# A change to a kernel

A Trainium2 kernel in raw Bass. Each change is traced through the code before it is run; then its result is given, and at the end why.

## The inputs

From the reference program:

~~~python
kernel_name = 'mk_adj_preln_d2_adj_r2_16781a'
_drawn_inputs = setup_inputs
def setup_inputs(seed: int=0):
    np.random.seed(seed)
    _w = jnp.asarray
    def _rec_inputs():
        import jax
        import jax.numpy as jnp
        _gk = jax.random.key(seed)
        x = -0.0002928 + 1 * jax.random.normal(jax.random.fold_in(_gk, 1), (4096, 256), jnp.float32)
        _a = jax.random.bernoulli(jax.random.fold_in(_gk, 2), 0.000976562, (4096, 4096))
        _af = _a.astype(jnp.float32)
        adj = _af
        return (x, adj)
    x, adj = _rec_inputs()
    def _L0_gnn_setup():
        import jax, jax.numpy as jnp
        import numpy as np
        N = 4096
        D_IN = 256
        D_OUT = 256
        NEG_BIG = -9000000000000000.0
        key = jax.random.key(seed)
        kx, ka, kw, kb, kn, ke = jax.random.split(key, 6)
        x = jax.random.normal(kx, (N, D_IN), dtype=jnp.float32)
        adj = (jax.random.uniform(ka, (N, N)) > 0.9).astype(jnp.float32)
        stdv = 1.0 / np.sqrt(D_OUT)
        weight = jax.random.uniform(kw, (D_IN, D_OUT), minval=-stdv, maxval=stdv, dtype=jnp.float32)
        bias = jax.random.uniform(kb, (D_OUT,), minval=-stdv, maxval=stdv, dtype=jnp.float32)
        node_w = jax.random.uniform(kn, (D_IN, 1), minval=-1.0, maxval=1.0, dtype=jnp.float32)
        stdv_e = 1.0 / np.sqrt(D_IN)
        edge_w = jax.random.uniform(ke, (D_IN, D_IN), minval=-stdv_e, maxval=stdv_e, dtype=jnp.float32)
        return {'x': x, 'adj': adj, 'weight': weight, 'bias': bias, 'node_w': node_w, 'edge_w': edge_w}
    _L0_gnn_all = _L0_gnn_setup()
    _L0_gnn_in = {k: v for k, v in _L0_gnn_all.items() if k in ('weight', 'bias', 'node_w', 'edge_w')}
    del _L0_gnn_all
    def _L1_gnn_setup():
        import jax, jax.numpy as jnp
        import numpy as np
        N = 4096
        DIN = 256
        DOUT = 256
        key = jax.random.key(seed)
        k1, k2, k3 = jax.random.split(key, 3)
        H_in = jax.random.normal(k1, (N, DIN), dtype=jnp.float32)
        u = jax.random.uniform(k2, (N, N), dtype=jnp.float32)
        upper = (u < 0.005).astype(jnp.float32)
        upper = jnp.triu(upper, k=1)
        A = upper + upper.T
        limit = np.sqrt(6.0 / (DIN + DOUT)).astype(np.float32)
        W = jax.random.uniform(k3, (DIN, DOUT), dtype=jnp.float32, minval=-limit, maxval=limit)
        return {'H_in': H_in, 'A': A, 'W': W}
    _L1_gnn_all = _L1_gnn_setup()
    _L1_gnn_in = {k: v for k, v in _L1_gnn_all.items() if k in ('W',)}
    del _L1_gnn_all
    return {'x': x, 'adj': adj, 'L0_gnn_weight': _L0_gnn_in['weight'], 'L0_gnn_bias': _L0_gnn_in['bias'], 'L0_gnn_node_w': _L0_gnn_in['node_w'], 'L0_gnn_edge_w': _L0_gnn_in['edge_w'], 'L1_gnn_W': _L1_gnn_in['W']}
def setup_inputs(seed=0):
    import zlib
    import numpy as np
    out = dict(_drawn_inputs(seed))
    spreads = {}
    factors = {'L0_gnn_weight': 8.0, 'L0_gnn_node_w': 8.0, 'L0_gnn_edge_w': 8.0}
    for name, (base, spread) in spreads.items():
        noise = np.random.default_rng([zlib.crc32(name.encode()), seed]).standard_normal(out[name].shape)
        drawn = base * np.exp(spread * noise) if base else spread * noise
        out[name] = jnp.asarray(drawn.astype(out[name].dtype))
    for name, factor in factors.items():
        out[name] = (out[name] * factor).astype(out[name].dtype)
    return out
~~~

## The kernel

This version passes the check below. Parts that the changes do not touch are left out, as marked.

~~~python
from contextlib import ExitStack
import concourse.bass as bass
from concourse import mybir
F32 = mybir.dt.float32
BF16 = mybir.dt.bfloat16
I32 = mybir.dt.int32
U32 = mybir.dt.uint32
ALU = mybir.AluOpType
ACT = mybir.ActivationFunctionType
AX = mybir.AxisListType
P = 128
N = 4096
D = 256
T = N // P
KC = D // P
SC = 512
NS = N // SC
NEG_BIG = -9000000000000000.0
EPS = 1e-5
RMAX = bass.bass_isa.ReduceOp.max
RADD = bass.bass_isa.ReduceOp.add
NQ = 4
QC = N // NQ
SEG_CAP = 8
L = NQ * SEG_CAP
CH = 5
# ... lines 27 to 34 stand in the diff
        self.sem, self.per = sem, per
    def by(self, ins):
        return ins.then_inc(self.sem, 1)
    def wait(self, eng, t, k=None):
        eng.wait_ge(self.sem, t * self.per + (self.per if k is None else k))
def edge_path(nc, flag, x, adj, w0, bias, node_w, edge_w, w1, out, table0, table1):
    adj_q = adj.rearrange("(t p) (q c) -> t p q c", p=P, q=NQ)
    x_t = x.rearrange("(t p) d -> p t d", p=P)
    t0_t = table0.rearrange("(t p) d -> p t d", p=P)
    t1_t = table1.rearrange("(t p) d -> p t d", p=P)
    out_t = out.rearrange("(t p) d -> t p d", p=P)
    ctx = ExitStack()
    with ctx:
        def sb(name, shape, dt=F32):
            return ctx.enter_context(nc.sbuf_tensor(name, shape, dt))
        def bank(name):
            return ctx.enter_context(nc.psum_tensor(name, [P, SC], F32))
        def sem(name):
            return ctx.enter_context(nc.semaphore(name))
        def sig(name, per=1):
            return Signal(sem(name), per)
        X = sb("X", [P, T, D])
        G = sb("G", [P, T, GW])
# ... lines 58 to 65 stand in the diff
        VE = sb("VE", [P, GRP, 2])
        RT2 = sb("RT2", [P, GRP, 2])
        RSTD = sb("RSTD", [P, T])
        NEGM = sb("NEGM", [P, T])
        DINV = sb("DINV", [P, T])
        MZ = sb("MZ", [P, KC, GW])
        EW = sb("EW", [P, KC, D])
        EWT = sb("EWT", [P, KC, D])
# ... lines 74 to 76 left out
        ones_row = sb("ones_row", [1, P])
        ones8 = sb("ones8", [P, SEG_CAP])
        col1 = sb("col1", [P, P])
        par1 = sb("par1", [P, 1])
        ident = sb("ident", [P, P])
        below = sb("below", [P, P])
# ... lines 83 to 94 stand in the diff
        RW = sb("RW", [P, 2, CH, P])
        HJ = sb("HJ", [P, SLOTS, CH, D])
# ... lines 97 to 116 stand in the diff
        junk = sb("junk", [P, NQ // 2, QC], BF16)
        Y2 = sb("Y2", [P, 2, D])
        OT = sb("OT", [P, 2, D])
        zs = sb("zs", [P, 8])
        badm = sb("badm", [P, T])
        badn = sb("badn", [P, T])
        bI, bS, bW, bZ, bO, bP = (bank(f"bank{i}") for i in range(6))
        bG = [bank("bank6"), bank("bank7")]
        in_w = sem("weights_in")
        in_x = [sem(f"x_in{i}") for i in range(T // GRP)]
        in_a = [sem(f"adj_in{i}") for i in range(ABUF)]
        c_pool = sem("pool_constants")
        c_dve = sem("dve_constants")
        c_mem = sem("slots_cleared")
        ewt_ps, ewt_sb, m_ps, m_sb = (sem(n) for n in ("edge_w_turned", "edge_w_T_kept", "m_product", "m_kept"))
        stat0, aggr0 = sig("stats0"), sig("means0")
        ve0, sq0, rstd0, negm0 = (sig(n) for n in ("var0", "root0", "rstd0", "negmean0"))
        h0, turned0, ht0, g_ps, g_sb = (sig(n) for n in ("h0", "h0_turned", "h0T_kept", "g_product", "g_kept"))
        stored0 = [sem(f"table0_stored{i}") for i in range(2)]
        z_dve, z_pool, z_act = sem("node_dve"), sem("node_pool"), sem("node_act")
        found, checked = sig("found", NQ), sig("squares_summed", 2)
        valid, node, count, prefix = sig("valid"), sig("node_listed"), sig("counted"), sig("prefix")
        place, half, negc, dist, rmat = sig("placed"), sig("half"), sig("negcentre"), sig("distance"), sig("rows_matrix")
        listed, match, jm, jr, nbr, row = (sig(n) for n in ("listed", "match", "nbr_masked", "nbr_summed", "nbr", "edge_row"))
        gath = [sem(f"gathered{i}") for i in range(SLOTS)]
# ... lines 142 to 150 stand in the diff
        stored1 = sem("table1_stored")
        end_d, end_p = sem("flag_dve"), sem("flag_pool")
        g1 = [sem(f"gathered_again{i}") for i in range(SLOTS)]
        rt1, y_ps, y_sb, o1_ps, o1_sb, o_add = (sig(n) for n in ("edge_matrix1", "y_product", "y_kept", "o1_product", "o1_kept", "o1_added"))
        stored = [sem(f"out_stored{i}") for i in range(2)]
# ... lines 156 to 163 stand in the diff
        @block.sync
        def _(sp):
            for i in range(NGRP):
                g = slice(i * GRP, (i + 1) * GRP)
                sp.dma_start(X[:, g, :], x_t[:, g, :]).then_inc(in_x[i], 16)
                if i == 0:
                    for dst, src in ((EW, edge_w), (W0, w0), (W1, w1)):
                        sp.dma_start(dst[:], src.rearrange("(c p) n -> p c n", p=P)).then_inc(in_w, 16)
                    with nc.allow_non_contiguous_dma(reason="256 values of the node weights"):
                        sp.dma_start(MZ[:, :, D:GW], node_w.rearrange("(c p) o -> p c o", p=P)).then_inc(in_w, 16)
                    sp.dma_start(BIAS[:], bias.rearrange("(o n) -> o n", o=1)).then_inc(in_w, 16)
            def load(t):
                if t >= ABUF:
                    found.wait(sp, t - ABUF)
                    checked.wait(sp, t - ABUF)
                sp.dma_start(A[:, t % ABUF, :, 0:QC], adj_q[t]).then_inc(in_a[t % ABUF], 16)
            for t in range(ABUF):
                load(t)
# ... lines 182 to 192 stand in the diff
                sp.dma_start(out_t[t], OT[:, t % 2, :]).then_inc(stored[t % 2], 16)
            for s in stored:
                sp.wait_ge(s, 16 * (T // 2))
        @block.gpsimd
        def _(g):
# ... lines 198 to 200 left out
            g.iota(epos[:], pattern=[[1, EDGES]], base=0, channel_multiplier=0, **f).then_inc(c_pool, 1)
            g.iota(eown[:], pattern=[[P, CH], [0, L]], base=1, channel_multiplier=1, **f).then_inc(c_pool, 1)
            g.iota(nbase[:], pattern=[[-QC, NQ], [0, SEG_CAP]], base=NONE, channel_multiplier=0, **f).then_inc(c_pool, 1)
# ... lines 204 to 207 left out
            for s in stored0:
                g.wait_ge(s, 16 * (NGRP // 2))
# ... lines 210 to 212 left out
            for t in range(T):
                nbr.wait(g, t)
                if t >= SLOTS:
                    zt_ps.wait(g, t - SLOTS)
                for c in range(CH):
# ... lines 218 to 224 stand in the diff
                else:
                    y_ps.wait(g, t - SLOTS)
                for c in range(CH):
# ... lines 228 to 234 stand in the diff
            V = nc.vector
            V.memset(ones8[:], 1.0).then_inc(c_dve, 1)
            V.memset(A[:, :, :, QC:], 1.0).then_inc(c_dve, 1)
            V.memset(ones_row[:], 1.0).then_inc(c_dve, 1)
            v.wait_ge(c_pool, 5)
            V.tensor_scalar(ident[:], col1[:], par1[:], None, ALU.is_equal).then_inc(c_dve, 1)
            V.tensor_scalar(below[:], col1[:], par1[:], None, ALU.is_gt).then_inc(c_dve, 1)
            for s in range(SLOTS):
                V.tensor_copy(LST[:, s, 2 * L:], par1[:]).then_inc(c_dve, 1)
            v.wait_ge(ewt_ps, 1)
            V.tensor_copy(EWT[:].rearrange("p c n -> p (c n)"), bW[:]).then_inc(ewt_sb, 1)
# ... lines 246 to 248 left out
            def stats0(i):
                gs = slice(i * GRP, (i + 1) * GRP)
                v.wait_ge(in_x[i], 16)
                for t in range(i * GRP, (i + 1) * GRP):
                    stat0.by(V.bn_stats(st[:, t % 2, :], X[:, t, :]))
                    stat0.wait(v, t)
                    aggr0.by(V.bn_aggr(MV[:, t, :], st[:, t % 2, :]))
                aggr0.wait(v, (i + 1) * GRP - 1)
                ve0.by(V.tensor_scalar_add(VE[:, :, 0], MV[:, gs, 1], EPS))
                sq0.wait(v, i)
# ... lines 259 to 267 stand in the diff
                    ht0.by(V.tensor_copy(RW[:, t % 2, 0:KC, :].rearrange("p c n -> p (c n)"), (bS, bW)[t % 2][:, 0:D]))
            g_sb.wait(v, T - 1)
            V.reduce_max(zs[:, 0:1], G[:, :, D], AX.X).then_inc(z_dve, 2)
            v.wait_ge(z_pool, 1)
            V.tensor_scalar_mul(zs[:, 2:3], zs[:, 1:2], -1.0).then_inc(z_dve, 1)
            v.wait_ge(z_pool, 2)
            V.reciprocal(zs[:, 5:6], zs[:, 4:5]).then_inc(z_dve, 1)
# ... lines 275 to 306 stand in the diff
                listed.wait(v, t)
                match.by(V.tensor_tensor(MAT[:, s], pl[:, :, 0:L], eown[:], ALU.is_equal))
                row.by(V.tensor_copy(ROW[:, t, :], pl[:, :, 2 * L]))
                match.wait(v, t)
                jm.by(V.tensor_tensor(tl[:], pl[:, :, L:2 * L], MAT[:, s], ALU.mult))
                jm.wait(v, t)
                jr.by(V.reduce_sum(js[:], tl[:], AX.X))
                jr.wait(v, t)
                nbr.by(V.tensor_scalar(NBR[:, t, :], js[:], -1.0, float(NONE), ALU.mult, ALU.add))
            def edge_matrix(t, signal):
                for c in range(CH):
                    ins = V.tensor_scalar(RT[:, t % SLOTS, c, :], col1[:], ROW[:, t, c:c + 1], None, ALU.is_equal)
                signal.by(ins)
            def scores(t, c):
                s = t % SLOTS
# ... lines 322 to 444 stand in the diff
                negm0.wait(a, i)
                if i >= 2:
                    a.wait_ge(stored0[i % 2], 16 * (i // 2))
                for t in range(i * GRP, (i + 1) * GRP):
# ... lines 449 to 477 stand in the diff
                    ins = S_.activation(RW[:, t % 2, c, :], RT[:, t % SLOTS, c, :], ACT.Copy, scale=WE[:, t % SLOTS, c:c + 1])
                rw.by(ins)
            def keep_z(t):
                zt_ps.wait(a, t)
# ... lines 482 to 510 stand in the diff
                    if t >= 2:
                        o1_ps.wait(a, t - 2)
                    y_sb.by(S_.copy(ZT[:, t % 2].rearrange("p c n -> p (c n)"), (bZ, bW)[t % 2][:, 0:D]))
                if t >= 1:
                    n = t - 1
# ... lines 516 to 518 left out
                    o1_sb.by(S_.activation(Y2[:, n % 2, :], (bO, bI)[n % 2][:, 0:D], ACT.Relu, scale=DINV[:, n:n + 1]))
        @block.tensor
        def _(pe):
            MM = nc.tensor.matmul
            pe.wait_ge(c_dve, 4)
            pe.wait_ge(in_w, 80)
            for k in range(KC):
                for d in range(KC):
                    mm = nc.tensor.transpose(bW[:, d * D + k * P:d * D + (k + 1) * P], EW[:, k, d * P:(d + 1) * P], ident[:])
            mm.then_inc(ewt_ps, 1)
            pe.wait_ge(ewt_sb, 1)
            for k in range(KC):
                for d in range(KC):
                    mm = MM(bI[:, k * D:(k + 1) * D], EWT[:, d, k * P:(k + 1) * P], EWT[:, d, :], start=d == 0, stop=d == KC - 1)
            mm.then_inc(m_ps, 1)
            pe.wait_ge(m_sb, 1)
            def turn0(t):
# ... lines 536 to 538 left out
                for c in range(KC):
                    mm = nc.tensor.transpose((bS, bW)[t % 2][:, c * P:(c + 1) * P], HST[:, t // GRP % 2, t % GRP, c * P:(c + 1) * P], ident[:])
                turned0.by(mm)
            def product0(t):
# ... lines 543 to 545 left out
                for c in range(KC):
                    mm = MM((bO, bZ)[t % 2][:, 0:GW], RW[:, t % 2, c, :], MZ[:, c, :], start=c == 0, stop=c == KC - 1)
                g_ps.by(mm)
# ... lines 549 to 555 left out
            def g_edges(t, j):
                n = 3 * t + j
                if n >= 2:
                    v = n - 2
                    pe.wait_ge(score.sem, 5 * (v // 3) + min(2 * (v % 3) + 2, CH))
                for c in range(2 * j, min(2 * j + 2, CH)):
                    mm = MM(bG[n % 2][:, (c % 2) * D:(c % 2 + 1) * D], R[:, t % SLOTS, c * P:(c + 1) * P], G[:, t, 0:D], start=True, stop=True)
                gexp.by(mm)
            def prefixes(t):
# ... lines 565 to 571 stand in the diff
                    zt_sb.wait(pe, t - 1)
                for d in range(KC):
                    for c in range(CH):
                        mm = MM(bZ[:, d * P:(d + 1) * P], HJ[:, t % SLOTS, c, d * P:(d + 1) * P], RW[:, t % 2, c, :], start=c == 0, stop=c == CH - 1)
                zt_ps.by(mm)
            def attended(t):
                zt_sb.wait(pe, t)
                if t >= 1:
# ... lines 580 to 585 stand in the diff
                rtm.wait(pe, t)
                if t >= 1:
                    smask.wait(pe, t - 1)
                for c in range(CH):
                    mm = MM(bS[:, 0:L], RT[:, t % SLOTS, c, :], SM[:, t % SLOTS, c, :], start=c == 0, stop=c == CH - 1)
                srow.by(mm)
            def to_edges(t):
                rmat.wait(pe, t)
                if t >= 1:
                    jm.wait(pe, t - 1)
                place.wait(pe, t)
                K = 2 * L + 1
# ... lines 598 to 630 stand in the diff
                rt1.wait(pe, t)
                if t >= 2:
                    y_sb.wait(pe, t - 2)
                b = (bZ, bW)[t % 2]
                for d in range(KC):
                    MM(b[:, d * P:(d + 1) * P], G[:, t, d * P:(d + 1) * P], ident[:], start=True, stop=False)
                    for c in range(CH):
                        mm = MM(b[:, d * P:(d + 1) * P], HJ[:, s, c, d * P:(d + 1) * P], RT[:, s, c, :], start=False, stop=c == CH - 1)
                y_ps.by(mm)
            def convolved(t):
# ... lines 641 to 643 left out
                for d in range(KC):
                    mm = MM((bO, bI)[t % 2][:, 0:D], ZT[:, t % 2, d, :], W1[:, d, :], start=d == 0, stop=d == KC - 1)
                o1_ps.by(mm)
            h1.wait(pe, T - 1)
# ... lines 648 to 652 left out
class Chain:
    def __init__(self, sem, per=0, base=0):
        self.sem, self.per, self.base, self.n = sem, per, base, 0
    def done(self, ins):
        self.n += 1
        ins.then_inc(self.sem, 1)
    def at(self, turn, k):
        return turn * self.per + (self.base + k)
    def link(self, eng, turn, ins):
        self.done(ins)
        eng.wait_ge(self.sem, self.at(turn, self.n))
def general_path(nc, flag, x, adj, w0, bias, node_w, edge_w, w1, out, table):
# ... lines 665 to 667 left out
    with ExitStack() as ctx:
        def sb(name, shape, dt=F32):
            return ctx.enter_context(nc.sbuf_tensor("general_" + name, shape, dt))
        def ps(name):
            return ctx.enter_context(nc.psum_tensor("general_" + name, [P, SC], F32))
        def sem(name):
            return ctx.enter_context(nc.semaphore(name))
        X = sb("X", [P, T, D])
        QT = sb("QT", [P, KC, N])
        SUP = sb("SUP", [P, T, D])
        AT = sb("AT", [P, N])
        S = sb("S", [P, N])
        PT = sb("PT", [P, 2, SC])
        W0 = sb("W0", [P, KC, D])
        EW = sb("EW", [P, KC, D])
        W1 = sb("W1", [P, KC, D])
        NW = sb("NW", [P, KC])
        BIAS = sb("BIAS", [P, D])
        ident = sb("ident", [P, P])
# ... lines 687 to 692 left out
        NATT = sb("NATT", [P, T])
# ... lines 694 to 699 left out
        g_in = sem("g_inputs")
        g_adj = sem("g_adj")
        g_id = sem("g_identity")
        g_tab = sem("g_table")
        g_back = sem("g_table_back")
        g_out = sem("g_out")
        g_pool = sem("g_pool")
        dsem = [sem(f"g_dve{i}") for i in range(4)]
        asem = [sem(f"g_act{i}") for i in range(4)]
        psem = [sem(f"g_pe{i}") for i in range(4)]
# ... lines 710 to 713 left out
        def layernorm(v, ch, t, src, act_sem, act_at):
            ch.link(v, t, nc.vector.tensor_scalar_mul(xc[:], src, 1.0))
            ch.link(v, t, nc.vector.reduce_sum(c1(0), xc[:], AX.X))
# ... lines 717 to 725 left out
        def _(sp):
            wanted = sp.value_load(flag[0:1, 0:1])
            with sp.If(wanted > 0):
# ... lines 729 to 733 left out
                sp.dma_start(X[:], x.rearrange("(t p) d -> p t d", p=P)).then_inc(g_in, 16)
# ... lines 735 to 738 left out
                sp.dma_start(BIAS[:], bias.rearrange("(o n) -> o n", o=1).broadcast_to([P, D])).then_inc(g_in, 16)
# ... lines 740 to 755 left out
        def _(g):
            wanted = g.value_load(flag[0:1, 0:1])
            with g.If(wanted > 0):
                g.memset(ident[:], 0.0).then_inc(g_id, 1)
# ... lines 760 to 765 left out
                g.partition_all_reduce(c1(10), c1(9), P, bass.bass_isa.ReduceOp.add).then_inc(g_pool, 1)
            g.nop()
        @block.vector
        def _(v):
            wanted = v.value_load(flag[0:1, 0:1])
            with v.If(wanted > 0):
                v.wait_ge(g_in, 96)
                ch = Chain(dsem[0], D1)
                with v.Fori(0, T) as t:
                    ch.n = 0
                    layernorm(v, ch, t, X[:, t, :], asem[0], t * A1 + 1)
# ... lines 777 to 789 left out
                with v.Fori(0, T) as t:
# ... lines 791 to 810 left out
                    layernorm(v, ch, t, X[:, t, :], asem[2], t * A2 + 10)
# ... lines 812 to 831 left out
        def _(a):
            wanted = a.value_load(flag[0:1, 0:1])
            with a.If(wanted > 0):
                with a.Fori(0, T) as t:
                    a.wait_ge(dsem[0], t * D1 + 6)
                    nc.scalar.activation(c1(4), c1(3), ACT.Sqrt).then_inc(asem[0], 1)
                    a.wait_ge(psem[0], t * P1 + 1)
                    nc.scalar.copy(hT[:].rearrange("p c n -> p (c n)"), psT[0][:, 0:D]).then_inc(asem[0], 1)
                    a.wait_ge(psem[0], t * P1 + 2)
                    nc.scalar.copy(QT[:, :, bass.ds(t * P, P)], psQ[:, 0:D].rearrange("p (c n) -> p c n", c=KC)).then_inc(asem[0], 1)
# ... lines 842 to 861 left out
        def _(pe):
            wanted = pe.value_load(flag[0:1, 0:1])
            with pe.If(wanted > 0):
                pe.wait_ge(g_id, 2)
                pe.wait_ge(g_in, 96)
                def turn(src):
                    for c in range(KC):
                        mm = nc.tensor.transpose(psT[0][:, c * P:(c + 1) * P], src[:, c * P:(c + 1) * P], ident[:])
                    return mm
                with pe.Fori(0, T) as t:
# ... lines 872 to 879 left out
                    for c in range(KC):
                        mm = nc.tensor.matmul(psZ[:, 0:1], hT[:, c, :], NW[:, c:c + 1], start=c == 0, stop=c == KC - 1)
                    mm.then_inc(psem[0], 1)
                    pe.wait_ge(asem[0], t * A1 + 3)
                def transposes(src, g):
                    for k in range(SC // P):
                        b = g * (SC // P) + k
                        mm = nc.tensor.transpose(psT[g % 2][:, k * P:(k + 1) * P], src[:, b * P:(b + 1) * P], ident[:])
                    return mm
                def products(g):
                    for k in range(SC // P):
                        b = g * (SC // P) + k
                        mm = nc.tensor.matmul(psO[:, 0:D], PT[:, g % 2, k * P:(k + 1) * P], SUP[:, b, :], start=b == 0, stop=b == T - 1)
                    return mm
                pe.wait_ge(dsem[0], T * D1)
                with pe.Fori(0, T) as t:
                    pe.wait_ge(dsem[2], t * D2 + D2 + 2)
                    for c in range(NS):
                        if c >= 2:
                            pe.wait_ge(dsem[2], t * D2 + D2 + 2 + 3 * (c - 2) + 2)
                        for k in range(KC):
                            mm = nc.tensor.matmul(psS[c % 2][:], qs[:, k, :], QT[:, k, c * SC:(c + 1) * SC], start=k == 0, stop=k == KC - 1)
# ... lines 902 to 932 left out
def build(nc, x, adj, w0, bias, node_w, edge_w, w1, out):
    with nc.sbuf_tensor("flag", [P, 1], I32) as flag:
        table0 = nc.dram_tensor("h0_rows", [N, D], F32, kind="Internal").ap()
        table1 = nc.dram_tensor("h1_rows", [N, D], F32, kind="Internal").ap()
# ... lines 937 to 954 left out
~~~

## The check

Each version is built for the chip and then run in the instruction-level simulator with its race detector on. The run must end, and the outputs must be finite and agree with the reference within bounds. A version can fail by a data race, a semaphore race, a deadlock, NaN or inf, wrong values, a read of memory that it has not written, or a refusal by the build. The simulator fills memory that was never written with NaN and refuses most reads of bytes that still belong to an earlier tile. The race detector takes semaphore waits and drains, with what follows from them, as order. Queue order serves between TensorE's matmuls and transposes, except in the row-tile case below; on another engine it does not order a compute instruction's write after an earlier compute instruction's read, whatever the distance. It also counts as data races, when nothing orders them, two engines on one PSUM bank and 32-partition quadrant, reads included; two matmuls from different row tiles of one tiling mode into one bank and quadrant; and two Pool instructions in which different Q7 cores both read or both write the same 16 partitions, the cores being counted from each operand's start partition. A wait on an engine's compute instruction covers its earlier compute instructions. Most reads of SBUF or PSUM bytes last written under another tensor's name are refused, padding included.

## Change 1, to the kernel above

~~~diff
--- before.py
+++ after.py
@@ -27,8 +27,11 @@
 EDGES = CH * P
 NONE = 2 * N
 SLOTS = 4
+LSLOTS = 8
+LEAD = 4
 ABUF = 3
 GRP = 8
+GROUPS = [(0, 8), (8, 16), (16, 24), (24, 30), (30, 32)]
 GW = D + 1
 class Signal:
     def __init__(self, sem, per=1):
@@ -58,8 +61,10 @@
         A = sb("A", [P, ABUF, NQ, QC + SEG_CAP])
         NBR = sb("NBR", [P, T, CH], U32)
         ROW = sb("ROW", [P, T, CH])
-        DEG = sb("DEG", [P, T])
-        ENDS = sb("ENDS", [P, T])
+        CUM = sb("CUM", [P, T, L])
+        DEG = CUM[:, :, L - 1]
+        HALF = sb("HALF", [P, T])
+        NEGC = sb("NEGC", [P, T])
         SQ = sb("SQ", [P, T, 2])
         NATT = sb("NATT", [P, T])
         MV = sb("MV", [P, T, 2])
@@ -83,12 +88,9 @@
         epos = sb("epos", [P, EDGES])
         eown = sb("eown", [P, CH, L])
         nbase = sb("nbase", [P, NQ, SEG_CAP])
-        IDX = sb("IDX", [P, SLOTS, NQ, SEG_CAP], U32)
-        VAL = sb("VAL", [P, SLOTS, L])
-        CUM = sb("CUM", [P, SLOTS, L])
+        IDX = sb("IDX", [P, LSLOTS, NQ, SEG_CAP], U32)
+        VAL = sb("VAL", [P, LSLOTS, L])
         LST = sb("LST", [P, SLOTS, 2 * L + 1])
-        HALF = sb("HALF", [P, SLOTS, 1])
-        NEGC = sb("NEGC", [P, SLOTS, 1])
         DIST = sb("DIST", [P, EDGES])
         R = sb("R", [P, SLOTS, EDGES])
         RT = sb("RT", [P, SLOTS, CH, P])
@@ -97,20 +99,18 @@
         MAT = sb("MAT", [P, SLOTS, CH, L])
         tl = sb("tl", [P, CH, L])
         js = sb("js", [P, CH])
-        prod = sb("prod", [P, D])
+        prod = sb("prod", [P, 2, D])
         sc = sb("sc", [P, SLOTS, CH])
         SM = sb("SM", [P, SLOTS, CH, L])
-        tw = sb("tw", [P, CH, L])
+        DF = sb("DF", [P, CH])
+        EE = sb("EE", [P, CH])
         WE = sb("WE", [P, SLOTS, CH])
         PEN = sb("PEN", [P, SLOTS, L])
         SR = sb("SR", [P, L])
         EX = sb("EX", [P, L])
-        WR = sb("WR", [P, SLOTS, L])
-        mx = sb("mx", [P, 1])
-        nmx = sb("nmx", [P, 1])
+        MS = sb("MS", [P, SLOTS, 2])
         es = sb("es", [P, 1])
         rs = sb("rs", [P, 1])
-        rn = sb("rn", [P, 1])
         ZT = sb("ZT", [P, 2, KC, P])
         st = sb("st", [P, 2, 6])
         HST = HJ[:].rearrange("p s c d -> p (s c d)")[:, 0:2 * GRP * D].rearrange("p (b t d) -> p b t d", b=2, t=GRP)
@@ -142,9 +142,9 @@
         rtm = sig("edge_matrix")
         gexp = sig("g_at_edges", 3)
         score, scm = sig("scores", CH), sig("scores_placed")
-        srow, smask, smax, snmax = sig("scores_by_row"), sig("scores_masked"), sig("row_max"), sig("row_negmax")
-        expd, inv, rn_, wrow = sig("exponentials"), sig("row_inverse"), sig("row_scale"), sig("row_weights")
-        wed, wm, wsum, rw = sig("weights_at_edges"), sig("weights_masked"), sig("edge_weight"), sig("weighted_matrix")
+        srow, smask, smax = sig("scores_by_row"), sig("scores_masked"), sig("row_max")
+        expd, inv, rscale = sig("exponentials"), sig("row_inverse"), sig("row_scale")
+        msed, diff, eexp, wedge, rw = sig("scale_at_edges"), sig("edge_difference"), sig("edge_exp"), sig("edge_weight"), sig("weighted_matrix")
         zt_ps, zt_sb, o_ps, x1, stat1, aggr1 = (sig(n) for n in ("z_product", "z_kept", "o_product", "x1", "stats1", "means1"))
         ve1, sq1, inv1, rd1, nm1 = (sig(n) for n in ("var1", "root1", "inverse1", "scale1", "negmean1"))
         h1 = sig("h1")
@@ -156,8 +156,9 @@
         NGRP = T // GRP
         block = ctx.enter_context(nc.Block())
         def keep1(sp, i):
-            h1.wait(sp, (i + 1) * GRP - 1)
-            sp.dma_start(t1_t[:, i * GRP:(i + 1) * GRP, :], G[:, i * GRP:(i + 1) * GRP, 0:D]).then_inc(stored1, 16)
+            a, b = GROUPS[i]
+            h1.wait(sp, b - 1)
+            sp.dma_start(t1_t[:, a:b, :], G[:, a:b, 0:D]).then_inc(stored1, 16)
         def g_keep(a, t):
             g_ps.wait(a, t)
             g_sb.by(nc.scalar.copy(G[:, t, :], (bO, bZ)[t % 2][:, 0:GW]))
@@ -182,11 +183,13 @@
             for i in range(NGRP):
                 h0.wait(sp, (i + 1) * GRP - 1)
                 sp.dma_start(t0_t[:, i * GRP:(i + 1) * GRP, :], HST[:, i % 2]).then_inc(stored0[i % 2], 16)
-            for t in range(ABUF, T):
+                if i > 0:
+                    load(ABUF + i - 1)
+            for t in range(ABUF + NGRP - 1, T):
                 load(t)
-                if t % GRP == GRP - 1 and t >= 3 * GRP - 1:
-                    keep1(sp, t // GRP - 2)
-            for i in range(NGRP - 2, NGRP):
+                if t == 28:
+                    keep1(sp, 0)
+            for i in range(1, len(GROUPS)):
                 keep1(sp, i)
             for t in range(T):
                 o_add.wait(sp, t)
@@ -218,7 +221,7 @@
                     g.indirect_dma_start(out=HJ[:, t % SLOTS, c, :], out_offset=None, in_=table0,
                                          in_offset=bass.IndirectOffsetOnAxis(ap=NBR[:, t, c:c + 1], axis=0),
                                          bounds_check=N - 1, oob_is_err=False).then_inc(gath[t % SLOTS], 16)
-            g.wait_ge(stored1, 16 * NGRP)
+            g.wait_ge(stored1, 16 * len(GROUPS))
             for t in range(T):
                 if t < SLOTS:
                     zt_ps.wait(g, T - SLOTS + t)
@@ -228,7 +231,7 @@
                     g.indirect_dma_start(out=HJ[:, t % SLOTS, c, :], out_offset=None, in_=table1,
                                          in_offset=bass.IndirectOffsetOnAxis(ap=NBR[:, t, c:c + 1], axis=0),
                                          bounds_check=N - 1, oob_is_err=False).then_inc(g1[t % SLOTS], 16)
-            g.wait_ge(end_d, 4)
+            g.wait_ge(end_d, 5)
             g.partition_all_reduce(zs[:, 7:8], zs[:, 6:7], P, RMAX).then_inc(end_p, 1)
         @block.vector
         def _(v):
@@ -259,9 +262,18 @@
                 rstd0.by(V.reciprocal(RSTD[:, gs], RT2[:, :, 0]))
                 rstd0.wait(v, i)
                 negm0.by(V.scalar_tensor_tensor(NEGM[:, gs], MV[:, gs, 0], -1.0, RSTD[:, gs], ALU.mult, ALU.mult))
+            def find(t, q):
+                if q == 0:
+                    v.wait_ge(in_a[t % ABUF], 16 * (t // ABUF + 1))
+                    if t >= LSLOTS:
+                        node.wait(v, t - LSLOTS)
+                found.by(V.max_index(IDX[:, t % LSLOTS, q, :], ones8[:], A[:, t % ABUF, q, :]))
             for i in range(NGRP):
                 stats0(i)
                 for t in range(i * GRP, (i + 1) * GRP):
+                    n = t * NQ * LEAD // T
+                    if (t + 1) * NQ * LEAD // T > n:
+                        find(n // NQ, n % NQ)
                     turned0.wait(v, t)
                     if t >= 2:
                         g_ps.wait(v, t - 2)
@@ -275,32 +287,24 @@
             v.wait_ge(z_dve, 4)
             V.tensor_scalar_mul(NATT[:], NATT[:], zs[:, 5:6]).then_inc(z_dve, 1)
             v.wait_ge(z_dve, 5)
-            def find(t, q):
-                if q == 0:
-                    v.wait_ge(in_a[t % ABUF], 16 * (t // ABUF + 1))
-                    if t >= SLOTS:
-                        node.wait(v, t - SLOTS)
-                found.by(V.max_index(IDX[:, t % SLOTS, q, :], ones8[:], A[:, t % ABUF, q, :]))
             def number(t):
-                s = t % SLOTS
+                s, z = t % LSLOTS, t % SLOTS
                 found.wait(v, t)
                 valid.by(V.tensor_scalar(VAL[:, s, :], IDX[:, s].rearrange("p q k -> p (q k)"), float(QC), None, ALU.is_lt))
-                node.by(V.tensor_tensor(LST[:, s, L:2 * L].rearrange("p (q k) -> p q k", q=NQ), nbase[:], IDX[:, s], ALU.subtract))
+                node.by(V.tensor_tensor(LST[:, z, L:2 * L].rearrange("p (q k) -> p q k", q=NQ), nbase[:], IDX[:, s], ALU.subtract))
                 valid.wait(v, t)
-                count.by(V.tensor_tensor_scan(CUM[:, s, :], VAL[:, s, :], VAL[:, s, :], 0.0, ALU.add, ALU.bypass))
+                count.by(V.tensor_tensor_scan(CUM[:, t, :], VAL[:, s, :], VAL[:, s, :], 0.0, ALU.add, ALU.bypass))
             def positions(t):
-                s = t % SLOTS
-                deg = CUM[:, s, L - 1:L]
+                h = HALF[:, t:t + 1]
+                count.wait(v, t)
+                half.by(V.tensor_scalar(h, CUM[:, t, L - 1:L], 0.5, -0.5, ALU.mult, ALU.add))
                 prefix.wait(v, t)
-                place.by(V.scalar_tensor_tensor(LST[:, s, 0:L], CUM[:, s, :], bP[:, 0:1], VAL[:, s, :], ALU.add, ALU.mult))
-                V.tensor_copy(DEG[:, t:t + 1], deg)
-                V.tensor_tensor(ENDS[:, t:t + 1], deg, bP[:, 0:1], ALU.add)
-                half.by(V.tensor_scalar(HALF[:, s, :], deg, 0.5, -0.5, ALU.mult, ALU.add))
+                place.by(V.scalar_tensor_tensor(LST[:, t % SLOTS, 0:L], CUM[:, t, :], bP[:, 0:1], VAL[:, t % LSLOTS, :], ALU.add, ALU.mult))
                 half.wait(v, t)
-                negc.by(V.tensor_scalar(NEGC[:, s, :], bP[:, 0:1], HALF[:, s, :], -1.0, ALU.add, ALU.mult))
+                negc.by(V.tensor_scalar(NEGC[:, t:t + 1], bP[:, 0:1], h, -1.0, ALU.add, ALU.mult))
             def rows_matrix(t):
                 dist.wait(v, t)
-                rmat.by(V.tensor_scalar(R[:, t % SLOTS, :], DIST[:], HALF[:, t % SLOTS, :], None, ALU.is_le))
+                rmat.by(V.tensor_scalar(R[:, t % SLOTS, :], DIST[:], HALF[:, t:t + 1], None, ALU.is_le))
             def lists(t):
                 s = t % SLOTS
                 pl = bI[:, 0:CH * (2 * L + 1)].rearrange("p (c k) -> p c k", c=CH)
@@ -322,123 +326,129 @@
                 n = 3 * t + c // 2
                 gexp.wait(v, t, c // 2 + 1)
                 v.wait_ge(gath[s], 16 * CH * (t // SLOTS + 1))
-                if 5 * t + c >= 1:
-                    v.wait_ge(score.sem, 5 * t + c)
-                score.by(V.tensor_tensor_reduce(out=prod[:], in0=bG[n % 2][:, (c % 2) * D:(c % 2 + 1) * D],
+                if CH * t + c >= 2:
+                    v.wait_ge(score.sem, CH * t + c - 1)
+                score.by(V.tensor_tensor_reduce(out=prod[:, (CH * t + c) % 2], in0=bG[n % 2][:, (c % 2) * D:(c % 2 + 1) * D],
                                                 in1=HJ[:, s, c, :], scale=1.0, scalar=0.0, op0=ALU.mult, op1=ALU.add,
                                                 accum_out=sc[:, s, c:c + 1]))
             def place_scores(t):
                 s = t % SLOTS
+                V.tensor_scalar(PEN[:, s, :], VAL[:, t % LSLOTS, :], NEG_BIG, -NEG_BIG, ALU.mult, ALU.add)
                 score.wait(v, t)
-                V.tensor_scalar(PEN[:, s, :], VAL[:, s, :], -NEG_BIG, NEG_BIG, ALU.mult, ALU.add)
                 scm.by(V.tensor_tensor(SM[:, s], MAT[:, s], sc[:, s, :].unsqueeze(2).broadcast_to([P, CH, L]), ALU.mult))
             def row_max(t):
                 s = t % SLOTS
                 srow.wait(v, t)
-                smask.by(V.tensor_tensor(SR[:], bS[:, 0:L], PEN[:, s, :], ALU.add))
+                smask.by(V.tensor_tensor(SR[:], PEN[:, s, :], bS[:, 0:L], ALU.subtract))
                 smask.wait(v, t)
-                smax.by(V.reduce_max(mx[:], SR[:], AX.X))
-                smax.wait(v, t)
-                snmax.by(V.tensor_scalar_mul(nmx[:], mx[:], -1.0))
-            def row_weights(t):
-                s = t % SLOTS
+                smax.by(V.tensor_reduce(MS[:, s, 0:1], SR[:], AX.X, ALU.min))
+            def row_scale(t):
                 expd.wait(v, t)
                 inv.by(V.reciprocal(rs[:], es[:]))
                 inv.wait(v, t)
-                rn_.by(V.tensor_tensor(rn[:], rs[:], NATT[:, t:t + 1], ALU.mult))
-                rn_.wait(v, t)
-                wrow.by(V.scalar_tensor_tensor(WR[:, s, :], EX[:], rn[:], VAL[:, s, :], ALU.mult, ALU.mult))
-            def edge_weights(t):
-                s = t % SLOTS
-                wed.wait(v, t)
-                wm.by(V.tensor_tensor(tw[:], bW[:, 0:CH * L].rearrange("p (c k) -> p c k", c=CH), MAT[:, s], ALU.mult))
-                wm.wait(v, t)
-                wsum.by(V.reduce_sum(WE[:, s, :], tw[:], AX.X))
-            def residual(t):
-                o_ps.wait(v, t)
-                x1.by(V.tensor_tensor(X[:, t, :], X[:, t, :], bO[:, 0:D], ALU.add))
+                rscale.by(V.tensor_tensor(MS[:, t % SLOTS, 1:2], rs[:], NATT[:, t:t + 1], ALU.mult))
+            def edge_difference(t):
+                msed.wait(v, t)
+                diff.by(V.tensor_tensor(DF[:], sc[:, t % SLOTS, :], bW[:, 0:2 * CH:2], ALU.add))
+            def edge_weight(t):
+                eexp.wait(v, t)
+                wedge.by(V.tensor_tensor(WE[:, t % SLOTS, :], EE[:], bW[:, 1:2 * CH:2], ALU.mult))
+            def stats1(t):
                 x1.wait(v, t)
                 stat1.by(V.bn_stats(st[:, t % 2, :], X[:, t, :]))
                 stat1.wait(v, t)
                 aggr1.by(V.bn_aggr(MV[:, t, :], st[:, t % 2, :]))
             def norm_a(i):
-                gs = slice(i * GRP, (i + 1) * GRP)
-                aggr1.wait(v, (i + 1) * GRP - 1)
-                V.tensor_scalar_add(VE[:, :, 0], MV[:, gs, 1], EPS)
-                ve1.by(V.tensor_scalar_add(VE[:, :, 1], DEG[:, gs], 1.0))
+                a, b = GROUPS[i]
+                aggr1.wait(v, b - 1)
+                V.tensor_scalar_add(VE[:, 0:b - a, 0], MV[:, a:b, 1], EPS)
+                ve1.by(V.tensor_scalar_add(VE[:, 0:b - a, 1], DEG[:, a:b], 1.0))
             def norm_b(i):
-                gs = slice(i * GRP, (i + 1) * GRP)
+                a, b = GROUPS[i]
                 sq1.wait(v, i)
-                inv1.by(V.reciprocal(RT2[:], RT2[:]))
+                inv1.by(V.reciprocal(RT2[:, 0:b - a], RT2[:, 0:b - a]))
                 inv1.wait(v, i)
-                V.tensor_copy(DINV[:, gs], RT2[:, :, 1])
-                rd1.by(V.tensor_tensor(RSTD[:, gs], RT2[:, :, 0], RT2[:, :, 1], ALU.mult))
+                V.tensor_copy(DINV[:, a:b], RT2[:, 0:b - a, 1])
+                rd1.by(V.tensor_tensor(RSTD[:, a:b], RT2[:, 0:b - a, 0], RT2[:, 0:b - a, 1], ALU.mult))
                 rd1.wait(v, i)
-                nm1.by(V.scalar_tensor_tensor(NEGM[:, gs], MV[:, gs, 0], -1.0, RSTD[:, gs], ALU.mult, ALU.mult))
+                nm1.by(V.scalar_tensor_tensor(NEGM[:, a:b], MV[:, a:b, 0], -1.0, RSTD[:, a:b], ALU.mult, ALU.mult))
             for i in range(T + 4):
-                a, u, w, y = i < T, 0 <= i - 1 < T, 0 <= i - 3 < T, 0 <= i - 4 < T
-                if a:
-                    find(i, 0)
+                f, u, w, c, y = i + LEAD < T, i < T, 0 <= i - 2 < T, 0 <= i - 3 < T, 0 <= i - 4 < T
+                if f:
+                    find(i + LEAD, 0)
                 if u:
-                    number(i - 1)
+                    number(i)
                 if w:
-                    edge_matrix(i - 3, rtm)
-                    scores(i - 3, 0)
-                    scores(i - 3, 1)
+                    scores(i - 2, 0)
+                    scores(i - 2, 1)
                 if u:
-                    positions(i - 1)
-                if a:
-                    find(i, 1)
+                    positions(i)
+                if f:
+                    find(i + LEAD, 1)
+                if c:
+                    row_max(i - 3)
                 if w:
-                    for c in range(2, CH):
-                        scores(i - 3, c)
-                    place_scores(i - 3)
+                    for k in range(2, CH):
+                        scores(i - 2, k)
+                if c:
+                    row_scale(i - 3)
                 if u:
-                    rows_matrix(i - 1)
-                if a:
-                    find(i, 2)
+                    rows_matrix(i)
+                if f:
+                    find(i + LEAD, 2)
+                if c:
+                    edge_difference(i - 3)
                 if w:
-                    row_max(i - 3)
+                    edge_matrix(i - 2, rtm)
+                    place_scores(i - 2)
+                if c:
+                    edge_weight(i - 3)
+                if f:
+                    find(i + LEAD, 3)
                 if u:
-                    lists(i - 1)
-                if w:
-                    row_weights(i - 3)
-                if a:
-                    find(i, 3)
+                    lists(i)
                 if y:
-                    residual(i - 4)
-                if w:
-                    edge_weights(i - 3)
-                if y and (i - 4) % GRP == GRP - 1:
-                    norm_a((i - 4) // GRP)
-                    norm_b((i - 4) // GRP)
+                    stats1(i - 4)
+                for n, (_, b) in enumerate(GROUPS):
+                    if b == i - 3:
+                        norm_a(n)
+                        norm_b(n)
             checked.wait(v, T - 1)
             V.tensor_reduce(badn[:], SQ[:], AX.X, ALU.add).then_inc(end_d, 1)
             v.wait_ge(end_d, 1)
             V.tensor_tensor(badm[:], badn[:], DEG[:], ALU.not_equal).then_inc(end_d, 1)
             v.wait_ge(end_d, 2)
-            V.scalar_tensor_tensor(badn[:], ENDS[:], float(EDGES), badm[:], ALU.is_gt, ALU.max).then_inc(end_d, 1)
+            V.tensor_tensor(badn[:], HALF[:], NEGC[:], ALU.subtract).then_inc(end_d, 1)
             v.wait_ge(end_d, 3)
+            V.scalar_tensor_tensor(badn[:], badn[:], float(EDGES - 1), badm[:], ALU.is_gt, ALU.max).then_inc(end_d, 1)
+            v.wait_ge(end_d, 4)
             V.reduce_max(zs[:, 6:7], badn[:], AX.X).then_inc(end_d, 1)
-            for t in range(T + 1):
+            for t in range(T + 2):
                 if t < T:
                     if t >= SLOTS:
                         y_ps.wait(v, t - SLOTS)
                     else:
                         zt_ps.wait(v, T - SLOTS + t)
                     edge_matrix(t, rt1)
-                if t >= 1:
-                    n = t - 1
+                if t >= 2:
+                    n = t - 2
                     o1_sb.wait(v, n)
                     if n >= 2:
                         v.wait_ge(stored[n % 2], 16 * (n // 2))
                     o_add.by(V.tensor_tensor(OT[:, n % 2, :], Y2[:, n % 2, :], X[:, n, :], ALU.add))
             v.wait_ge(end_p, 1)
             V.tensor_copy(flag[:], zs[:, 7:8]).then_inc(end_d, 1)
-            v.wait_ge(end_d, 5)
+            v.wait_ge(end_d, 6)
         @block.scalar
         def _(a):
             S_ = nc.scalar
+            def squares(t, j):
+                if j == 0:
+                    a.wait_ge(in_a[t % ABUF], 16 * (t // ABUF + 1))
+                if 2 * t + j >= 1:
+                    a.wait_ge(checked.sem, 2 * t + j)
+                n = NQ // 2
+                checked.by(S_.activation(junk[:], A[:, t % ABUF, j * n:(j + 1) * n, 0:QC], ACT.Square, accum_out=SQ[:, t, j:j + 1]))
             for i in range(NGRP):
                 ve0.wait(a, i)
                 sq0.by(S_.activation(RT2[:, :, 0], VE[:, :, 0], ACT.Sqrt))
@@ -449,29 +459,28 @@
                     h0.by(S_.activation(HST[:, i % 2, t % GRP, :], X[:, t, :], ACT.Relu, bias=NEGM[:, t:t + 1], scale=RSTD[:, t:t + 1]))
                     if t >= 2:
                         g_keep(a, t - 2)
+                    n = t * 2 * LEAD // T
+                    if (t + 1) * 2 * LEAD // T > n:
+                        squares(n // 2, n % 2)
             g_keep(a, T - 2)
             g_keep(a, T - 1)
             a.wait_ge(z_dve, 3)
             S_.activation(NATT[:], G[:, :, D], ACT.Exp, bias=zs[:, 2:3], accum_out=zs[:, 3:4]).then_inc(z_act, 1)
-            def squares(t, j):
-                if j == 0:
-                    a.wait_ge(in_a[t % ABUF], 16 * (t // ABUF + 1))
-                if 2 * t + j >= 1:
-                    a.wait_ge(checked.sem, 2 * t + j)
-                n = NQ // 2
-                checked.by(S_.activation(junk[:], A[:, t % ABUF, j * n:(j + 1) * n, 0:QC], ACT.Square, accum_out=SQ[:, t, j:j + 1]))
             def distance(t):
                 negc.wait(a, t)
                 if t >= 1:
                     rmat.wait(a, t - 1)
-                dist.by(S_.activation(DIST[:], epos[:], ACT.Abs, bias=NEGC[:, t % SLOTS, :]))
+                dist.by(S_.activation(DIST[:], epos[:], ACT.Abs, bias=NEGC[:, t:t + 1]))
             def exponent(t):
-                snmax.wait(a, t)
-                if t >= 1:
-                    wrow.wait(a, t - 1)
-                expd.by(S_.activation(EX[:], SR[:], ACT.Exp, bias=nmx[:], accum_out=es[:]))
+                smax.wait(a, t)
+                if t >= 1:
+                    inv.wait(a, t - 1)
+                expd.by(S_.activation(EX[:], SR[:], ACT.Exp, bias=MS[:, t % SLOTS, 0:1], scale=-1.0, accum_out=es[:]))
+            def edge_exponent(t):
+                diff.wait(a, t)
+                eexp.by(S_.activation(EE[:], DF[:], ACT.Exp))
             def weigh(t):
-                wsum.wait(a, t)
+                wedge.wait(a, t)
                 if t >= 2:
                     zt_ps.wait(a, t - 2)
                 for c in range(CH):
@@ -482,29 +491,48 @@
                 if t >= 2:
                     o_ps.wait(a, t - 2)
                 zt_sb.by(S_.copy(ZT[:, t % 2].rearrange("p c n -> p (c n)"), bZ[:, 0:D]))
+            def keep_x1(t):
+                o_ps.wait(a, t)
+                x1.by(S_.copy(X[:, t, :], bO[:, 0:D]))
             def next_h(t):
-                if t % GRP == 0:
-                    nm1.wait(a, t // GRP)
+                for n, (b, _) in enumerate(GROUPS):
+                    if b == t:
+                        nm1.wait(a, n)
                 h1.by(S_.activation(G[:, t, 0:D], X[:, t, :], ACT.Relu, bias=NEGM[:, t:t + 1], scale=RSTD[:, t:t + 1]))
+            made = 0
+            ready = 0
             for i in range(T + 4):
-                if 0 <= i - 4 < T:
+                y = 0 <= i - 4 < T
+                if y:
                     weigh(i - 4)
+                if i < T:
+                    distance(i)
+                if y:
                     keep_z(i - 4)
-                if 0 <= i - 1 < T:
-                    distance(i - 1)
-                if i < T:
-                    squares(i, 0)
                 if 0 <= i - 3 < T:
                     exponent(i - 3)
-                if i < T:
-                    squares(i, 1)
-                if 0 <= i - 4 < T and (i - 4) % GRP == GRP - 1:
-                    ve1.wait(a, (i - 4) // GRP)
-                    sq1.by(S_.activation(RT2[:], VE[:], ACT.Sqrt))
-                if i - 4 - GRP >= 0:
-                    next_h(i - 4 - GRP)
-            for t in range(T - GRP, T):
-                next_h(t)
+                if i + LEAD < T:
+                    squares(i + LEAD, 0)
+                if 0 <= i - 3 < T:
+                    edge_exponent(i - 3)
+                if y:
+                    keep_x1(i - 4)
+                if i + LEAD < T:
+                    squares(i + LEAD, 1)
+                if made < ready:
+                    next_h(made)
+                    made += 1
+                for n, (b, e) in enumerate(GROUPS):
+                    if e == i - 3:
+                        while made < ready:
+                            next_h(made)
+                            made += 1
+                        ve1.wait(a, n)
+                        sq1.by(S_.activation(RT2[:, 0:e - b], VE[:, 0:e - b], ACT.Sqrt))
+                        ready = e
+            while made < T:
+                next_h(made)
+                made += 1
             for t in range(T + 1):
                 if t < T:
                     y_ps.wait(a, t)
@@ -565,7 +593,7 @@
                 count.wait(pe, t)
                 if t >= 1:
                     negc.wait(pe, t - 1)
-                prefix.by(MM(bP[:, 0:1], below[:], CUM[:, t % SLOTS, L - 1:L], start=True, stop=True))
+                prefix.by(MM(bP[:, 0:1], below[:], CUM[:, t, L - 1:L], start=True, stop=True))
             def weighted(t):
                 rw.wait(pe, t)
                 if t >= 1:
@@ -580,6 +608,7 @@
                     x1.wait(pe, t - 1)
                 for d in range(KC):
                     MM(bO[:, 0:D], ZT[:, t % 2, d, :], W0[:, d, :], start=d == 0, stop=False)
+                MM(bO[:, 0:D], ident[:], X[:, t, :], start=False, stop=False)
                 o_ps.by(MM(bO[:, 0:D], ones_row[:], BIAS[:], start=False, stop=True))
             def by_row(t):
                 scm.wait(pe, t)
@@ -598,33 +627,33 @@
                 for c in range(CH):
                     mm = MM(bI[:, c * K:(c + 1) * K], R[:, t % SLOTS, c * P:(c + 1) * P], LST[:, t % SLOTS, :], start=True, stop=True)
                 listed.by(mm)
-            def weights_edges(t):
-                wrow.wait(pe, t)
-                if t >= 1:
-                    wm.wait(pe, t - 1)
+            def scale_edges(t):
+                rscale.wait(pe, t)
+                if t >= 1:
+                    wedge.wait(pe, t - 1)
                 for c in range(CH):
-                    mm = MM(bW[:, c * L:(c + 1) * L], R[:, t % SLOTS, c * P:(c + 1) * P], WR[:, t % SLOTS, :], start=True, stop=True)
-                wed.by(mm)
+                    mm = MM(bW[:, 2 * c:2 * c + 2], R[:, t % SLOTS, c * P:(c + 1) * P], MS[:, t % SLOTS, :], start=True, stop=True)
+                msed.by(mm)
             pe.wait_ge(c_dve, 5 + SLOTS)
             for i in range(T + 4):
-                u, w, y = 0 <= i - 1 < T, 0 <= i - 3 < T, 0 <= i - 4 < T
+                u, w, c, y = i < T, 0 <= i - 2 < T, 0 <= i - 3 < T, 0 <= i - 4 < T
+                if c:
+                    by_row(i - 3)
                 if w:
-                    g_edges(i - 3, 0)
-                    g_edges(i - 3, 1)
+                    g_edges(i - 2, 0)
+                    g_edges(i - 2, 1)
                 if u:
-                    prefixes(i - 1)
+                    prefixes(i)
                 if y:
                     weighted(i - 4)
                 if w:
-                    g_edges(i - 3, 2)
+                    g_edges(i - 2, 2)
                 if y:
                     attended(i - 4)
-                if w:
-                    by_row(i - 3)
+                if c:
+                    scale_edges(i - 3)
                 if u:
-                    to_edges(i - 1)
-                if w:
-                    weights_edges(i - 3)
+                    to_edges(i)
             def gathered_sum(t):
                 s = t % SLOTS
                 pe.wait_ge(g1[s], 16 * CH * (t // SLOTS + 1))
~~~

### Trace

1. Diff, in order.
- Constants: LSLOTS=8, LEAD=4, five GROUPS.
- Buffers: CUM becomes [P,32,32], with DEG a view of it. HALF and NEGC become [P,32]. IDX and VAL get 8 slots, prod gets 2. DF, EE and MS are new; ENDS, tw, WR, mx, nmx and rn go.
- Signals: rscale, msed, diff, eexp and wedge replace the weight ones.
- Sync: keep1 by groups; loads 3 to 5 move among the table0 stores; keep1(0) follows load(28).
- Pool: stored1 target 80, end_d target 5.
- Vector: early finds, new softmax, shorter pipeline lag, overflow test from HALF−NEGC, layer two one turn later.
- Scalar: early squares, edge exponent, keep_x1, paced next_h.
- TensorE: X added through ident into bO, scale_edges into bW, new order.

2. Space. Taking the omitted lines 74 to 76 as W0, W1 and BIAS (the names used), the running sum is: X and G 65664; A 49536, giving 115200; through DINV 121984; MZ, EW, EWT, W0, W1, BIAS give 133256; constants to nbase 138668; IDX, VAL, LST 141756; DIST, R, RT 164796; RW, HJ 190396; MAT through st 201328; junk, Y2, OT, zs, badm, badn 209808; flag 209812. The usable figure is about 208 KiB, so about 3000 bytes remain, more than small padding per tensor takes.

3. Early find. With 16 pieces over 32 trips, odd t takes piece t//2: t=1 runs find(0,0), t=31 find(3,3). Are ones8 and A's pad columns visible by then? stats0(0) has already done `stat0.wait(v, t)` for a later Vector instruction, which covers both memsets. find(3,0) falls at t=25 and wants in_a[0] at 32, from load(3).

4. Can those loads lock? load(3) stands after the store that waits h0(15) and needs found(0) and checked(0), both issued at t=7. load(4) follows h0(23) and needs tile 1, issued at t=15. load(5) follows h0(31) and needs tile 2, t=23. load(6) needs tile 3, t=31. squares(3,0) is at t=27, after load(3) is free. No cycle. In the main loop find(i+4) needs load(i+4), which needs tile i+1, found at turn i−3.

5. Does keep1(0) after load(28) starve load(29)? It waits h1(7). Scalar makes next_h(0) at i=12 and next_h(7) at i=19; find(29) is at i=25. h1(7) depends on nothing beyond tile 23. It closes.

6. Slots.
- IDX: find(t) waits node(t−8), which covers valid.
- VAL[t%8]: last read is PEN at i=t+2, before scm; by_row waits scm, row_max waits srow at i=t+3; the rewrite is at i=t+8.
- R: scale_edges(t) reads it at i=t+3, and Vector waits msed(t) before rewriting at i=t+4.
- RT: weigh(t) reads at i=t+4; stats1(t) waits x1(t), later on Scalar; the rewrite is at i=t+6.
- sc: diff(t) is covered by eexp(t), awaited in edge_weight.
- prod: score number 5t+c waits for 5t+c−1 completions, so the user two back is done.

7. Single buffers. The removed wrow and wm waits protected EX, rn and bW. SR is rewritten after expd of the previous tile. rs: rscale(t−1) precedes msed(t−1), which Vector awaited. es and EX: `inv.wait(a, t - 1)`, and inv itself waited expd. DF: Vector waited eexp(t−1). EE: at the same Scalar turn weigh(t−1) waits wedge(t−1), its reader, before edge_exponent(t). bW: scale_edges(t) waits wedge(t−1), issued after diff(t−1). All ordered.

8. Arithmetic. PEN is 0 when valid and 9e15 otherwise; SR is −score or 9e15; its min is −max. Exp with scale −1 and bias min gives exp(score−max), invalid 0. A row of degree 0 gives exp(0)=1 for 32 places, sum 32, no inf. scale_edges picks one row per edge, so DF = score−max and WE = exp(DF)·NATT/sum, as before. Unused edge places: R has no row, so G there is 0, sc is 0 with finite HJ, EE=1 and the second bW column is 0. The 9e15 of an empty row meets only zeros in R. Finite.

9. Can sc at unused places read NaN from HJ? The clearing lines are left out and the change leaves them alone; HST shares 4096 of HJ's 5120 words, and the clearing of HJ has c_mem.

10. PSUM. In bW each two-column matmul has start and stop, so clearing bits hurts no sum. In bO start is only at d=0 and the X and bias products add. keep_x1 waits o_ps; attended(t) waits x1(t−1). bP: place and negc read it before negc's count, awaited by the next prefixes. Each new Vector instruction has one PSUM tensor. X is rewritten by Scalar only after o_ps covers the ident product.

11. Groups. e=8 is met at i=11, after stats1(7); e=32 at i=35, the last trip. VE and RT2 slices are 8, 8, 8, 6, 2, written after sq1 of the previous group. Scalar reaches sq1 without needing anything Vector issues after norm_a. At i=33 and 35 the older next_h are drained before sq1, and nm1 for them already exists.

12. Cross-engine turn i. Vector scores(i−2,0..1) need g_edges(i−2,0); prefixes(i) then needs only count(i) and negc(i−1). weighted(i−4) needs weigh, whose wedge is from turn i−1. g_edges(i−2,2) waits 5t+2 scores, already issued. distance, exponent, msed, eexp, wedge and to_edges follow in a consistent order. No cycle.

13. End test. HALF−NEGC = prefix+degree−1 against 639 equals the old ends>640. badn is rewritten after end_d 2; flag makes end_d 6, awaited. Layer two: o_add(n) at trip n+2, last n=31; rt1(n+1) is issued before its o1_sb wait.

14. Forecast. The riskiest new access is EE, a single buffer written by Scalar while Vector may still read; weigh's wait on wedge(t−1) closes it. No fault was found in the printed lines, so a pass is expected, with doubt left for the omitted lines.

Verdict before the run: it passes the check (chance of passing: 88 in 100).

### Result

The version passed the check.

## Why change 1 passed

A near version failed with a data race:

~~~text
RaceCondition: Single-core race (core 0)
READ(CUM) without proper synchronization with prior op WRITE(CUM) which is DVE instruction #143, but this READ is only synchronized with DVE instructions through #141.
Prior Instruction I-1576 : DVE TensorScalarPtr wait:S[valid]>=1 out=[dt.float32@CUM_set:[[1024, 128], [1, 32]]] in=[dt.float32@VAL_set:[[256, 128], [1, 32]], 0, dt.float32@VAL_set:[[256, 128], [1, 32]]] op0=AluOpType.add reverse0=False op1=AluOpType.bypass reverse1=False apply_transpose=False is_tensor_scalar_addr=False is_scalar_tensor_tensor=True is_tensor_tensor_scan=True negate_second_output=False  update:S[counted]++1
[cut]
~~~

From that version to this one:

~~~diff
--- before.py
+++ after.py
@@ -297,4 +297,5 @@
             def positions(t):
                 h = HALF[:, t:t + 1]
+                count.wait(v, t)
                 half.by(V.tensor_scalar(h, CUM[:, t, L - 1:L], 0.5, -0.5, ALU.mult, ALU.add))
                 prefix.wait(v, t)
~~~

The moved read at most risk is `HALF`. In the old `positions`, every read of `CUM` came after `prefix.wait(v, t)`. That wait covered the scan, because TensorE issues `prefixes` only after `count.wait(pe, t)`. The change computes `HALF` before `prefix.wait`, so it needs its own order. `count.wait(v, t)` supplies it: `count` is incremented by the scan that writes `CUM[:, t, :]`.

The near version differs only by that line. Its message names the scan as DVE #143, updating `counted`, and says the read is synchronized only through #141. In `number` the order is `valid`, `node`, scan, and only `valid` is waited on, which fits #141 to #143. The printed part of the message does not name the reader, but only the `half` instruction fits: every other reader of `CUM` comes after a wait that covers the scan.

The rule comes from the message and the Trainium skill's VectorE page: queue order does not make a read after a write safe on VectorE. That page measured a tail of a just-written tile read stale, and one intervening Vector instruction removing it. In the first two turns `scores` is not yet called, so `half` directly follows the scan and reads its last column. Harm on a chip is likely, not run.

`EE`, `rs`, `bW` and the load order are also held by the waits the trace quotes.

The trace in hindsight. The forecast was right. Steps 4, 6, 7 and 12 decided it, since they order the loads and the reused slots and buffers. The trace never asked what orders the moved `HALF` read of `CUM` after the scan. Step 12 mentions `count(i)` only for `prefixes`, and step 14 named `EE` as the riskiest access.

Step 10 is false in "Each new Vector instruction has one PSUM tensor": `smax`, `rscale` and the new `half` read none, and the true statement is at most one.

The space sum recounts to 209812 and about 3000 left. It took the omitted lines for W0, W1 and BIAS on a guess, and step 9 rested on left-out clearing lines; the pass settles both doubts for the simulator.

To carry over. When a change moves a VectorE read ahead of a wait on another engine's result, check whether that wait had also ordered the read after an earlier VectorE write, and look for a direct wait on that write.
